# A change to a kernel

A Trainium2 kernel in Tile for eight cores. Each change is traced through the code before it is run; then its result is given, and at the end why.

## The inputs

From the reference program:

~~~python
kernel_name = 'mk_seq_postln_d2_jaxref_r8_9afc93'
~~~

The reference program's inputs, by name, type and shape, before any split over the cores:

~~~text
L0_attn_hidden_states: bfloat16 [4, 512, 256]
L0_attn_w_qkv: bfloat16 [256, 768]
L0_attn_b_qkv: bfloat16 [768]
L0_attn_w_out: bfloat16 [256, 256]
L0_attn_b_out: bfloat16 [256]
L0_ffn_amp_w: bfloat16 [256, 256]
L0_ffn_amp_b: bfloat16 [256]
L0_ffn_ph_w: bfloat16 [256, 256]
L0_ffn_ph_b: bfloat16 [256]
L0_ffn_ent_w: bfloat16 [2, 256, 1024]
L0_ffn_ent_b: bfloat16 [2, 1024]
L0_ffn_ent_pw: bfloat16 [2, 1024, 256]
L0_ffn_ent_pb: bfloat16 [2, 256]
L0_ffn_path_w: bfloat16 [2, 2, 256, 256]
L0_ffn_path_b: bfloat16 [2, 2, 256]
L0_ffn_phase: bfloat16 [2, 2, 256]
L0_ffn_ln3_g: bfloat16 [2, 256]
L0_ffn_ln3_b: bfloat16 [2, 256]
L0_ffn_ln4_g: bfloat16 [2, 256]
L0_ffn_ln4_b: bfloat16 [2, 256]
L1_attn_cos: bfloat16 [512, 16]
L1_attn_sin: bfloat16 [512, 16]
L1_attn_Wq: bfloat16 [256, 256]
L1_attn_Wk: bfloat16 [256, 256]
L1_attn_Wv: bfloat16 [256, 256]
L1_attn_Wo: bfloat16 [256, 256]
L1_ffn_W1: bfloat16 [6, 1024, 256]
L1_ffn_B1: bfloat16 [6, 1024]
L1_ffn_W2: bfloat16 [6, 256, 1024]
L1_ffn_B2: bfloat16 [6, 256]
L1_ffn_LN_G: bfloat16 [5, 256]
L1_ffn_LN_B: bfloat16 [5, 256]
~~~

## The kernel

This version passes the check below. Parts that the changes do not touch are left out, as marked.

~~~python
import math
import numpy as np
import ml_dtypes
import concourse.tile as tile
import concourse.bass as bass
from concourse import mybir
AF = mybir.ActivationFunctionType
OP = mybir.AluOpType
BF = mybir.dt.bfloat16
F32 = mybir.dt.float32
I32 = mybir.dt.int32
AX = mybir.AxisListType
def input_shard_spec():
    return {"L0_attn_hidden_states": (("core_a", "core_b"), None, None)}
def _tables():
# ... lines 16 to 24 left out
        for half in range(2):
# ... lines 26 to 47 left out
    ident = np.eye(128)
# ... lines 49 to 51 left out
    hsel = np.zeros((128, 8))
    for h in range(8):
        hsel[16 * h:16 * h + 16, h] = 1.0
    e0 = np.zeros((128, 256))
    e0[0] = 1.0
    cst = np.concatenate([ident, bd, hsel, e0], axis=1)
# ... lines 58 to 61 left out
def kernel(tc, ins, outs):
    nc = tc.nc
    T = _tables()
    tbl = {k: nc.inline_tensor(v, name="tbl_" + k) for k, v in T.items()}
    out = outs[0]
    I = {k: v for k, v in ins.items()}
    from contextlib import ExitStack
    with ExitStack() as es:
# ... lines 70 to 72 left out
        def C(shape, name, dt=BF):
            return cpool.tile(shape, dt, name=name)
        def W(shape, tag, dt=BF, bufs=2):
            return wpool.tile(shape, dt, name=tag, tag=tag, bufs=bufs)
        def PA(name, shape=(128, 512), dt=F32):
            return psum.tile(list(shape), dt, name=name, tag="A", bufs=4)
        def PB(name, shape=(128, 512), dt=F32):
            return psum.tile(list(shape), dt, name=name, tag="B", bufs=2)
        alt = [0]
        def PD(name, shape=(128, 512), dt=F32):
            return psum.tile(list(shape), dt, name=name, tag="D", bufs=1)
        def PX(name, shape=(128, 512), dt=F32):
            return psum.tile(list(shape), dt, name=name, tag="C", bufs=1)
        def PC(name, shape=(128, 512), dt=F32):
            alt[0] += 1
            return PD(name, shape, dt) if alt[0] % 2 else PX(name, shape, dt)
        pid_sp = nc.sync.partition_id()
        hb_sp = pid_sp % 2
        pid_v = nc.vector.partition_id()
        hb_v = pid_v % 2
        x = I["L0_attn_hidden_states"]
        xT = C([128, 2, 512], "xT")
# ... lines 95 to 104 stand in the diff
        e0 = cst[:, 264:520]
        tk = C([128, 512], "tk")
        nc.sync.dma_start(out=tk[:], in_=tbl["tk"][:, :])
        tq = C([128, 256], "tq")
        nc.sync.dma_start(out=tq[:], in_=tbl["tq"][bass.ds(hb_sp * 128, 128), :])
        msk = C([128, 2, 64], "msk")
        nc.sync.dma_start(out=msk[:], in_=tbl["mask"][bass.ds(hb_sp * 128, 128), :].rearrange("p (a b) -> p a b", b=64))
        warm = C([128, 272], "warm")
        nc.vector.memset(warm[:], 0.0)
        wact = C([128, 2], "wact", F32)
        nc.vector.memset(wact[:], 0.0)
        wqa = C([128, 2, 16, 32], "wqa")
        wka = C([128, 2, 16, 32], "wka")
# ... lines 118 to 121 left out
        va = C([128, 4, 16, 17], "va")
        nc.gpsimd.memset(va[:, :, :, 16:17], 1.0)
        nc.gpsimd.memset(wb[0:1, 0, :, 28:29], 1.0)
        def augment(eng, dk, dq, src):
            n = dk.shape[1]
            rep = lambda d, lo, w: src[:, :, lo:lo + w].unsqueeze(2).to_broadcast([d.shape[0], n, 2, w])
            swp = dk[:, :, 20:28].rearrange("p n (r c) -> p n r c", r=2)
            eng.tensor_copy(out=dk[:, :, 0:12], in_=src[:, :, 20:32])
            eng.tensor_copy(out=dk[:, :, 12:20].rearrange("p n (r c) -> p n r c", r=2), in_=rep(dk, 16, 4))
            eng.tensor_copy(out=swp[:, :, :, 0:2], in_=rep(dk, 18, 2))
            eng.tensor_copy(out=swp[:, :, :, 2:4], in_=rep(dk, 16, 2))
            eng.tensor_copy(out=dq[:, :, 0:12], in_=src[:, :, 4:16])
# ... lines 134 to 142 stand in the diff
            nonlocal r0
            nc.gpsimd.dma_start(out=rows[r0:r0 + n, :], in_=ap)
            R[key] = r0
            r0 += n
        bvap = I["L0_attn_b_qkv"].rearrange("(a h c) -> a h c", a=2, h=8)[:, :, 32:48]
# ... lines 148 to 154 stand in the diff
        addrows("amp_b", I["L0_ffn_amp_b"].rearrange("(a p) -> a p", p=128), 2)
        addrows("ph_b", I["L0_ffn_ph_b"].rearrange("(a p) -> a p", p=128), 2)
        for nm in ("ln3_g", "ln3_b", "ln4_g", "ln4_b"):
            addrows(nm, I["L0_ffn_" + nm].rearrange("l (a p) -> (l a) p", p=128), 4)
        rws = C([128, 5, 256], "rws")
        nc.gpsimd.memset(rws[:], 0.0)
        entpb = C([1, 2, 256], "entpb")
        nc.gpsimd.dma_start(out=entpb[:], in_=I["L0_ffn_ent_pb"][None, :, :])
        addrows("LN_G", I["L1_ffn_LN_G"].rearrange("l (a p) -> (l a) p", p=128), 10)
        addrows("LN_B", I["L1_ffn_LN_B"].rearrange("l (a p) -> (l a) p", p=128), 10)
        addrows("B1", I["L1_ffn_B1"].rearrange("i (t p) -> (i t) p", p=128), 48)
        addrows("B2", I["L1_ffn_B2"].rearrange("i (t p) -> (i t) p", p=128), 12)
        def load_w(key, kt, n, eng=nc.sync, ap=None):
            t = C([128, kt, n], "w_" + key)
            a = I[key] if ap is None else ap
            eng.dma_start(out=t[:], in_=a.rearrange("(k p) f -> p k f", p=128))
# ... lines 171 to 175 left out
        wout = load_w("L0_attn_w_out", 2, 256)
        ampw = load_w("L0_ffn_amp_w", 2, 256)
        phw = load_w("L0_ffn_ph_w", 2, 256)
        entT, entp = [], []
        pathT = [[None, None], [None, None]]
        for l in range(2):
# ... lines 182 to 184 left out
            entp.append(t)
            for p in range(2):
                pathT[l][p] = load_wT(f"path{l}{p}", I["L0_ffn_path_w"][l, p], 2, 256)
        wq1 = load_wT("q1", I["L1_attn_Wq"], 2, 256)
        wk1 = load_wT("k1", I["L1_attn_Wk"], 2, 256)
        wv1 = load_wT("v1", I["L1_attn_Wv"], 2, 256)
        wo1 = load_wT("o1", I["L1_attn_Wo"], 2, 256)
        w1T, w2T = [], []
        for i in range(6):
            w1T.append(load_wT(f"f1_{i}", I["L1_ffn_W1"][i], 2, 1024))
            w2T.append(load_wT(f"f2_{i}", I["L1_ffn_W2"][i], 8, 256))
        mhalf = C([128, 1], "mhalf", F32)
        nc.vector.memset(mhalf[:], -0.5)
        negone = C([128, 1], "negone", F32)
        nc.vector.memset(negone[:], -1.0)
        stats = []
        for i in range(4):
            st = C([128, 9], f"stat{i}", F32)
# ... lines 203 to 218 stand in the diff
            for k in range(2):
                nc.tensor.matmul(pv[:], xT[:, k, 128 * kb:128 * kb + 128], wqkv[:, k, :].rearrange("p (h c) -> p h c", c=48)[:, :, 32:48], start=(k == 0), stop=(k == 1))
            nc.scalar.copy(out=va[:, kb, :, 0:16], in_=pv[:].rearrange("p (h c) -> p h c", c=16))
        kT = C([128, 4, 512], "kT")
        qT = C([128, 4, 256], "qT")
        bcol = C([128, 8], "bcol", F32)
        def qk(t):
            pk = PX("pk")
            if t == 0:
                pbias = PA("pbias", (128, 8))
                for u in range(8):
                    nc.tensor.matmul(pbias[:, u:u + 1], wb[:, u // 4, 4 * (u % 4):4 * (u % 4) + 4, :].rearrange("p h c -> p (h c)"), e0[:, 0:1], start=True, stop=True)
                nc.vector.tensor_copy(out=bcol[:], in_=pbias[:])
            for k in range(2):
                nc.tensor.matmul(pk[:], wka[:, k, 4 * t:4 * t + 4, :].rearrange("p h c -> p (h c)"), xT[:, k, :], start=(k == 0), stop=(k == 1))
            pq = PD("pq", (128, 256))
            for k in range(2):
                nc.tensor.matmul(pq[:], wqa[:, k, 4 * t:4 * t + 4, :].rearrange("p h c -> p (h c)"), xqT[:, k, :], start=(k == 0), stop=(k == 1))
            nc.vector.scalar_tensor_tensor(out=kT[:, t, :], in0=pk[:], scalar=bcol[:, t:t + 1], in1=tk[:], op0=OP.add, op1=OP.mult)
            nc.vector.scalar_tensor_tensor(out=qT[:, t, :], in0=pq[:], scalar=bcol[:, 4 + t:5 + t], in1=tq[:], op0=OP.add, op1=OP.mult)
        def attention(po, fill):
            groups = [("A", 0, 0), ("A", 0, 1), ("A", 1, 0), ("A", 1, 1), ("A", 2, 0), ("A", 2, 1), ("A", 3, 0), ("B", 0), ("A", 3, 1), ("B", 1)]
            ps, pt = {}, {}
            def mm(o, j, t, kb):
                return lambda: nc.tensor.matmul(o, kT[32 * j:32 * j + 32, t, 128 * kb:128 * kb + 128], qT[32 * j:32 * j + 32, t, 0:256 - 64 * kb], start=True, stop=True, tile_position=(32 * j, 0))
            def scores(g):
# ... lines 245 to 247 left out
                for u in range(2):
                    if g[0] == "A":
                        j = 2 * g[2] + u
                        for kb, lo, n in ((0, 0, 256), (1, 256, 192), (3, 448, 64)):
                            todo[u].append(mm(tiles[u][:, lo:lo + n], j, g[1], kb))
                    else:
                        j = 2 * g[1] + u
                        for t in range(4):
                            todo[u].append(mm(tiles[u][:, 128 * t:128 * t + 128], j, t, 2))
                for a, b in zip(*todo):
                    a()
                    b()
            def exps(g):
                p = W([128, 2, 512], "p" + g[0], bufs=4 if g[0] == "A" else 2)
                pt[g] = p
                for u in range(2):
# ... lines 264 to 286 stand in the diff
            def edge(tt, first):
                nc.tensor.matmul(po[tt][:], warm[:, 0:128], warm[:].rearrange("p (h c) -> p h c", c=17), start=first, stop=not first)
            edge(0, True)
            edge(1, True)
            scores(groups[0])
            fill(-1)
            for i, g in enumerate(groups):
                exps(g)
                if i + 1 < len(groups):
                    scores(groups[i + 1])
                if i:
                    pv(groups[i - 1])
                fill(i)
# ... lines 300 to 336 stand in the diff
                nc.tensor.matmul(pc0[:], colb[:, R["bv"] + k:R["bv"] + k + 1], wout[:, k, :], start=(k == 0), stop=False)
            for k in range(2):
# ... lines 339 to 362 stand in the diff
                    nc.tensor.matmul(pw[:, 128 * ft:128 * ft + 128], pbm[:, i:i + 1], ident, start=(p == 0), stop=(p == 1))
            nc.vector.tensor_copy(out=rws[0:1, 3 + l, :], in_=pw[:])
        po = [PB("po0", (128, 16, 17)), PB("po1", (128, 16, 17))]
        qk(0)
        def fill(i):
            if i == -1:
# ... lines 369 to 385 stand in the diff
        def resid(py, zT, tt, stop=False):
            for k in range(2):
                nc.tensor.matmul(py[:, 128 * k:128 * k + 128], zT[:, k, 128 * tt:128 * tt + 128], ident, start=False, stop=stop and k == 1)
        def lin(py, zT, w, tt, start=False, stop=True):
            for k in range(2):
                nc.tensor.matmul(py[:, 0:256], zT[:, k, 128 * tt:128 * tt + 128], w[:, k, :], start=start and k == 0, stop=stop and k == 1)
        lnc = [0]
        def ln_stats(py):
            st = stats[lnc[0] % 4]
            lnc[0] += 1
            nc.vector.bn_stats(st[:, 0:6], py[:, 0:256])
            mv = W([128, 2], "mv", F32, 4)
            nc.vector.bn_aggr(mv[:], st[:])
            rs = W([128, 1], "rs", F32, 4)
            nc.gpsimd.tensor_tensor(rs[:], mv[:, 1:2], mhalf[:], OP.pow)
            return mv, rs
        def ln_final(py, dst):
            mv, rs = ln_stats(py)
            nc.vector.tensor_scalar(dst, py[:, 0:256], mv[:, 0:1], rs[:], OP.subtract, OP.mult)
        def ln_T(py, dstT, g=None, b=None, both_v=False):
            mv, rs = ln_stats(py)
            yc = W([128, 256], "yc", bufs=3)
            nc.vector.tensor_scalar(yc[:], py[:, 0:256], mv[:, 0:1], None, OP.subtract)
            dg = W([128, 128], "dg", bufs=3)
            nc.vector.tensor_scalar(dg[:], ident, rs[:], None, OP.mult)
            pt = PC("pt", (128, 2, 128))
            for k in range(2):
                nc.tensor.matmul(pt[:, k, :], yc[:, 128 * k:128 * k + 128], dg[:], start=True, stop=True)
            if g is None:
                nc.scalar.copy(out=dstT, in_=pt[:])
            else:
                for k in range(2):
                    if k == 0 and not both_v:
                        nc.scalar.activation(dstT[:, k, :], pt[:, k, :], AF.Identity, bias=b[k], scale=g[k])
                    else:
                        nc.vector.tensor_scalar(dstT[:, k, :], pt[:, k, :], g[k], b[k], OP.mult, OP.add)
        def transp(xn, dstT):
            pt = PC("ptb", (128, 2, 128), BF)
# ... lines 424 to 593 stand in the diff
~~~

## The check

Each version is built for the chip and then run in the instruction-level simulator with its race detector on. The run must end, and the outputs must be finite and agree with the reference within bounds. A version can fail by a data race, a semaphore race, a deadlock, NaN or inf, wrong values, a read of memory that it has not written, or a refusal by the build. The simulator fills memory that was never written with NaN and refuses most reads of bytes that still belong to an earlier tile. Tile gives a tile its slot at its first write; tiles of one tag take their slots in the order in which the code first writes them, while other ready work may be reordered; a deadlock over slots is found when the kernel is built.

## Change 1, to the kernel above

~~~diff
--- before.py
+++ after.py
@@ -95,10 +95,13 @@
         nc.sync.dma_start(out=xT[:], in_=x[0, :, :], transpose=True)
         wqkv = C([128, 2, 768], "wqkv")
         nc.scalar.dma_start(out=wqkv[:], in_=I["L0_attn_w_qkv"].rearrange("(k p) f -> p k f", p=128))
+        rows3 = C([32, 128], "rows3")
+        nc.vector.memset(rows3[:], 0.0)
+        nc.gpsimd.dma_start(out=rows3[0:8, :], in_=I["L0_ffn_phase"].rearrange("l p (a f) -> (l p a) f", f=128))
         bq = C([1, 768], "bq")
         nc.gpsimd.dma_start(out=bq[:], in_=I["L0_attn_b_qkv"][None, :])
         cst = C([128, 520], "cst")
-        nc.scalar.dma_start(out=cst[:], in_=tbl["cst"][:, :])
+        nc.sync.dma_start(out=cst[:], in_=tbl["cst"][:, :])
         ident = cst[:, 0:128]
         bdm = cst[:, 128:256]
         hsel = cst[:, 256:264]
@@ -134,9 +137,7 @@
             eng.tensor_copy(out=dq[:, :, 12:28].rearrange("p n (r c) -> p n r c", r=4), in_=src[:, :, 0:4].unsqueeze(2).to_broadcast([dq.shape[0], n, 4, 4]))
         augment(nc.gpsimd, wb[0:1, 0], wb[0:1, 1], bq[:].rearrange("p (h c) -> p h c", c=48))
         rows = C([128, 128], "rows")
-        rows3 = C([32, 128], "rows3")
         nc.gpsimd.memset(rows[:], 0.0)
-        nc.gpsimd.memset(rows3[:], 0.0)
         R = {}
         r0 = 0
         def addrows(key, ap, n):
@@ -148,7 +149,6 @@
         nc.gpsimd.dma_start(out=rows[0:2, :].rearrange("a (h c) -> a h c", c=16), in_=bvap)
         R["bv"] = 0
         r0 = 2
-        nc.gpsimd.dma_start(out=rows3[0:8, :], in_=I["L0_ffn_phase"].rearrange("l p (a f) -> (l p a) f", f=128))
         nc.gpsimd.dma_start(out=rows3[8:16, :], in_=I["L0_ffn_path_b"].rearrange("l p (a f) -> (l p a) f", f=128))
         addrows("ent_b", I["L0_ffn_ent_b"].rearrange("l (a p) -> (l a) p", p=128), 16)
         addrows("b_out", I["L0_attn_b_out"].rearrange("(a p) -> a p", p=128), 2)
@@ -203,16 +203,45 @@
             nc.vector.memset(st[:, 6:8], 0.0)
             nc.vector.memset(st[:, 8:9], 256e-5)
             stats.append(st)
-        ALL = {mybir.EngineType.PE, mybir.EngineType.Activation, mybir.EngineType.DVE}
+        cols = C([128, 160], "cols", F32)
+        ph0 = C([128, 16], "ph0", F32)
+        ph1 = C([128, 8], "ph1", F32)
+        modc = C([128, 8], "modc", F32)
+        pbm = C([128, 8], "pbm")
+        dgm = C([128, 8, 128], "dgm")
+        MAG = 12582912.0
+        SQ2 = math.sqrt(2.0)
+        def mod_angle():
+            pr = PD("pr3", (128, 32), BF)
+            nc.tensor.transpose(pr[:], rows3[:], ident[0:32, 0:32])
+            nc.vector.tensor_scalar(ph0[:], pr[:, 0:16], math.pi / 4, None, OP.add)
+            nc.vector.tensor_scalar(ph1[:], ph0[:, 0:8], 1.0 / (2 * math.pi), MAG, OP.mult, OP.add)
+            nc.vector.tensor_scalar(ph1[:], ph1[:], -MAG, -2 * math.pi, OP.add, OP.mult)
+            nc.vector.tensor_tensor(ph1[:], ph0[:, 0:8], ph1[:], OP.add)
+            nc.vector.tensor_scalar(ph1[:], ph1[:], 3.141592, -3.141592, OP.min, OP.max)
+        def mod_sin():
+            nc.scalar.activation(modc[:], ph1[:], AF.Sin)
+            nc.scalar.activation(wact[:, 1:2], wact[:, 0:1], AF.Exp)
+        def mod_rest():
+            pr = PD("pr4", (128, 32), BF)
+            nc.tensor.transpose(pr[:], rows3[:], ident[0:32, 0:32])
+            nc.vector.tensor_copy(out=cols[:, 128:160], in_=pr[:])
+            nc.vector.tensor_scalar(modc[:], modc[:], SQ2, None, OP.mult)
+            nc.vector.tensor_tensor(pbm[:], modc[:], cols[:, 136:144], OP.mult)
+            for i in range(8):
+                nc.gpsimd.tensor_scalar(dgm[:, i, :], ident, modc[:, i:i + 1], None, OP.mult)
+        ALL = {mybir.EngineType.PE, mybir.EngineType.Activation, mybir.EngineType.DVE, mybir.EngineType.Pool}
         man = ExitStack()
         man.enter_context(tc.manual_schedule(engines=ALL))
         pwm = PD("pwm", (128, 256))
         for i in range(18):
             nc.tensor.matmul(pwm[:], warm[:, 0:128], warm[:, 0:256], start=True, stop=True)
-        nc.scalar.activation(wact[:, 1:2], wact[:, 0:1], AF.Exp)
+        nc.scalar.activation(wact[:, 1:2], wact[:, 0:1], AF.Silu)
         xqT = C([128, 2, 256], "xqT")
         for i, t in enumerate((3, 2, 1, 0)):
             nc.vector.tensor_copy(out=xqT[:, :, 64 * i:64 * i + 64], in_=xT[:, :, bass.ds(hb_v * 64 + 128 * t, 64)])
+        mod_angle()
+        mod_sin()
         augment(nc.vector, wka[:].rearrange("p k h c -> p (k h) c"), wqa[:].rearrange("p k h c -> p (k h) c"), wqkv[:].rearrange("p k (h c) -> p (k h) c", c=48))
         for kb in range(4):
             pv = PA("pv", (128, 256))
@@ -264,23 +293,25 @@
                     nc.scalar.activation(p[:, u, :], ps[g][u][:], AF.Exp)
                 if g[0] == "A":
                     nc.vector.tensor_tensor(p[:, :, 192:256], p[:, :, 192:256], msk[:], OP.mult)
-                    for u in range(2):
-                        nc.vector.tensor_tensor(p[:, u, 384:512], p[:, u, 384:512], msk[:].rearrange("p a b -> p (a b)"), OP.mult)
+                    pp = p[:, :, 384:512].rearrange("p u (a b) -> p u a b", a=2)
+                    nc.vector.tensor_tensor(pp, pp, msk[:].unsqueeze(1).to_broadcast([128, 2, 2, 64]), OP.mult)
                 else:
                     for u in range(2):
                         pp = p[:, u, :].rearrange("p (t c) -> p t c", t=4)[:, :, 64:128]
                         nc.vector.tensor_tensor(pp, pp, msk[:, 0:1, :].to_broadcast([128, 4, 64]), OP.mult)
             def pv(g):
                 p = pt[g]
-                for u in range(2):
-                    if g[0] == "A":
-                        h = 4 * g[1] + 2 * g[2] + u
+                if g[0] == "A":
+                    hs = [4 * g[1] + 2 * g[2] + u for u in range(2)]
+                    for u, h in enumerate(hs):
+                        nc.tensor.matmul(po[0][0:64, h, :], p[:, u, 448:512], va[:, 3, h, :], start=False, stop=False)
+                        nc.tensor.matmul(po[1][0:64, h, :], p[:, u, 384:448], va[:, 1, h, :], start=False, stop=False)
+                    for u, h in enumerate(hs):
                         nc.tensor.matmul(po[0][:, h, :], p[:, u, 0:128], va[:, 0, h, :], start=False, stop=False)
                         nc.tensor.matmul(po[0][:, h, :], p[:, u, 256:384], va[:, 1, h, :], start=False, stop=False)
-                        nc.tensor.matmul(po[0][0:64, h, :], p[:, u, 448:512], va[:, 3, h, :], start=False, stop=False)
-                        nc.tensor.matmul(po[1][0:64, h, :], p[:, u, 384:448], va[:, 1, h, :], start=False, stop=False)
                         nc.tensor.matmul(po[1][:, h, :], p[:, u, 128:256], va[:, 0, h, :], start=False, stop=False)
-                    else:
+                else:
+                    for u in range(2):
                         for t in range(4):
                             h = 4 * t + 2 * g[1] + u
                             nc.tensor.matmul(po[0][:, h, :], p[:, u, 128 * t:128 * t + 128], va[:, 2, h, :], start=False, stop=False)
@@ -300,37 +331,16 @@
             edge(1, False)
             pv(groups[-1])
             edge(0, False)
-        cols = C([128, 160], "cols", F32)
         colb = C([128, 64], "colb")
         hampb = C([128, 2], "hampb", F32)
-        ph0 = C([128, 8], "ph0", F32)
-        ph1 = C([128, 8], "ph1", F32)
-        modc = C([128, 8], "modc", F32)
-        pbm = C([128, 8], "pbm")
-        dgm = C([128, 8, 128], "dgm")
-        MAG = 12582912.0
-        SQ2 = math.sqrt(2.0)
         def col(key, i=0):
             return cols[:, R[key] + i:R[key] + i + 1]
         def prep_cols():
-            pr = PD("pr", (128, 160), BF)
+            pr = PD("pr", (128, 128), BF)
             nc.tensor.transpose(pr[:, 0:128], rows[:], ident)
-            nc.tensor.transpose(pr[:, 128:160], rows3[:], ident[0:32, 0:32])
-            nc.vector.tensor_copy(out=cols[:], in_=pr[:])
+            nc.vector.tensor_copy(out=cols[:, 0:128], in_=pr[:])
             nc.vector.tensor_copy(out=colb[:], in_=pr[:, 0:64])
             nc.vector.tensor_scalar(hampb[:], cols[:, R["amp_b"]:R["amp_b"] + 2], 0.5, None, OP.mult)
-            nc.vector.tensor_scalar(ph0[:], cols[:, 128:136], math.pi / 4, None, OP.add)
-            nc.vector.tensor_scalar(ph1[:], ph0[:], 1.0 / (2 * math.pi), MAG, OP.mult, OP.add)
-            nc.vector.tensor_scalar(ph1[:], ph1[:], -MAG, -2 * math.pi, OP.add, OP.mult)
-            nc.vector.tensor_tensor(ph0[:], ph0[:], ph1[:], OP.add)
-            nc.vector.tensor_scalar(ph0[:], ph0[:], 3.141592, -3.141592, OP.min, OP.max)
-        def prep_mod():
-            nc.scalar.activation(wact[:, 1:2], wact[:, 0:1], AF.Silu)
-            nc.scalar.activation(modc[:], ph0[:], AF.Sin)
-            nc.vector.tensor_scalar(modc[:], modc[:], SQ2, None, OP.mult)
-            nc.vector.tensor_tensor(pbm[:], modc[:], cols[:, 136:144], OP.mult)
-            for i in range(8):
-                nc.gpsimd.tensor_scalar(dgm[:, i, :], ident, modc[:, i:i + 1], None, OP.mult)
         def prep_row0():
             pc0 = PD("pc0", (1, 256))
             for k in range(2):
@@ -339,24 +349,31 @@
                 nc.tensor.matmul(pc0[:, 128 * k:128 * k + 128], colb[:, R["b_out"] + k:R["b_out"] + k + 1], ident, start=False, stop=(k == 1))
             nc.vector.tensor_copy(out=rws[0:1, 0, :], in_=pc0[:])
         weff, wpath = [C([128, 2, 256], f"we{l}") for l in range(2)], [C([128, 2, 256], f"wp{l}") for l in range(2)]
-        def prep_ent(l, dt):
-            pw = PD("pw", (128, 256))
-            for k in range(8):
+        pws = {}
+        def prep_ent(l, dt, lo=0, hi=8):
+            if lo == 0:
+                pws["e"] = PD("pw", (128, 256))
+            pw = pws["e"]
+            for k in range(lo, hi):
                 nc.tensor.matmul(pw[:], entT[l][:, k, 128 * dt:128 * dt + 128], entp[l][:, k, :], start=(k == 0), stop=(k == 7))
-            nc.vector.tensor_copy(out=weff[l][:, dt, :], in_=pw[:])
-        def prep_entb(l):
-            pw = PD("pwb", (1, 256))
-            for k in range(8):
+            if hi == 8:
+                nc.scalar.copy(out=weff[l][:, dt, :], in_=pw[:])
+        def prep_entb(l, lo=0, hi=8):
+            if lo == 0:
+                pws["b"] = PD("pwb", (1, 256))
+            pw = pws["b"]
+            for k in range(lo, hi):
                 nc.tensor.matmul(pw[:], colb[:, R["ent_b"] + 8 * l + k:R["ent_b"] + 8 * l + k + 1], entp[l][:, k, :], start=(k == 0), stop=(k == 7))
-            nc.vector.tensor_tensor(rws[0:1, 1 + l, :], pw[:], entpb[:, l, :], OP.add)
+            if hi == 8:
+                nc.vector.tensor_tensor(rws[0:1, 1 + l, :], pw[:], entpb[:, l, :], OP.add)
         def prep_path(l):
             pm = PD("pm", (128, 2, 256))
             for ct in range(2):
                 for ft in range(2):
                     for p in range(2):
                         nc.tensor.matmul(pm[:, ct, 128 * ft:128 * ft + 128], pathT[l][p][:, ft, 128 * ct:128 * ct + 128], dgm[:, 4 * l + 2 * p + ft, :], start=(p == 0), stop=(p == 1))
-            nc.vector.tensor_copy(out=wpath[l][:], in_=pm[:])
-            pw = PD("pwb", (1, 256))
+            nc.scalar.copy(out=wpath[l][:], in_=pm[:])
+            pw = PD("pwc", (1, 256))
             for ft in range(2):
                 for p in range(2):
                     i = 4 * l + 2 * p + ft
@@ -369,17 +386,21 @@
                 qk(1)
             elif i == 0:
                 qk(2)
-            elif i == 2:
+            elif i == 1:
                 qk(3)
+            elif i == 3:
+                prep_cols()
             elif i == 4:
-                prep_cols()
+                prep_row0()
+                mod_rest()
             elif i == 5:
-                prep_row0()
-            elif i in (6, 7):
-                prep_ent(0, i - 6)
+                prep_entb(0, 0, 4)
+            elif i == 6:
+                prep_entb(0, 4, 8)
+            elif i == 7:
+                prep_path(0)
         attention(po, fill)
-        prep_mod()
-        man.close()
+        nc.scalar.activation(wact[:, 1:2], wact[:, 0:1], AF.Silu)
         def bias_row(py, lhs, row):
             nc.tensor.matmul(py[:, 0:256], lhs, row, start=True, stop=False)
         e0m = e0[:, 0:128]
@@ -424,170 +445,240 @@
             for k in range(2):
                 nc.tensor.transpose(pt[:, k, :], xn[:, 128 * k:128 * k + 128], ident)
             nc.scalar.copy(out=dstT, in_=pt[:])
-        with tc.manual_schedule(engines={mybir.EngineType.Pool}):
-            x1T = C([128, 2, 256], "x1T")
+        def together(gens, fillers=()):
+            gens = list(gens)
+            fillers = list(fillers)
+            while gens:
+                for g in list(gens):
+                    if next(g, "end") == "end":
+                        gens.remove(g)
+                if fillers:
+                    f = fillers.pop(0)
+                    if f is not None:
+                        f()
+            for f in fillers:
+                if f is not None:
+                    f()
+        def ln_gen(py, dstT, g=None, b=None):
+            st = stats[lnc[0] % 4]
+            lnc[0] += 1
+            nc.vector.bn_stats(st[:, 0:6], py[:, 0:256])
+            mv = W([128, 2], "mv", F32, 4)
+            nc.vector.bn_aggr(mv[:], st[:])
+            rs = W([128, 1], "rs", F32, 4)
+            nc.gpsimd.tensor_tensor(rs[:], mv[:, 1:2], mhalf[:], OP.pow)
+            yield
+            yc = W([128, 256], "yc", bufs=3)
+            nc.vector.tensor_scalar(yc[:], py[:, 0:256], mv[:, 0:1], None, OP.subtract)
+            yield
+            dg = W([128, 128], "dg", bufs=3)
+            nc.vector.tensor_scalar(dg[:], ident, rs[:], None, OP.mult)
+            pt = PC("pt", (128, 2, 128))
+            for k in range(2):
+                nc.tensor.matmul(pt[:, k, :], yc[:, 128 * k:128 * k + 128], dg[:], start=True, stop=True)
+            yield
+            if g is None:
+                nc.scalar.copy(out=dstT, in_=pt[:])
+            else:
+                nc.scalar.activation(dstT[:, 0, :], pt[:, 0, :], AF.Identity, bias=b[0], scale=g[0])
+                nc.vector.tensor_scalar(dstT[:, 1, :], pt[:, 1, :], g[1], b[1], OP.mult, OP.add)
+            yield
+        x1T = C([128, 2, 256], "x1T")
+        def out_proj(tt):
+            py = PB2("py", (128, 256))
+            bias_row(py, e0m, rws[:, 0, :])
+            resid(py, xqT, tt)
+            rec = W([128, 16, 1], "rec", F32)
+            nc.vector.reciprocal(rec[:], po[tt][:, :, 16:17])
+            o = W([128, 16, 16], "o")
+            nc.vector.tensor_tensor(o[:], po[tt][:, :, 0:16], rec[:].to_broadcast([128, 16, 16]), OP.mult)
+            yield
+            of = o[:].rearrange("p h c -> p (h c)")
+            pt = PC("ptb", (128, 2, 128), BF)
+            for k in range(2):
+                nc.tensor.transpose(pt[:, k, :], of[:, 128 * k:128 * k + 128], ident)
+            oT = W([128, 2, 128], "oT")
+            nc.scalar.copy(out=oT[:], in_=pt[:])
+            yield
+            lin(py, oT, wout, 0)
+            yield from ln_gen(py, x1T[:, :, 128 * tt:128 * tt + 128])
+        def PB2(name, shape):
+            return PA(name, shape)
+        ent = lambda l, dt: (lambda: prep_ent(l, dt))
+        together([out_proj(1), out_proj(0)], [None, None, ent(0, 0), None, None, None])
+        hT = C([128, 2, 256], "hT0")
+        def gates(f):
+            pp = PA("pp", (128, 256))
+            for k in range(2):
+                nc.tensor.matmul(pp[:], phw[:, k, 128 * f:128 * f + 128], x1T[:, k, :], start=(k == 0), stop=(k == 1))
+            th = W([128, 256], "th", F32)
+            nc.scalar.activation(th[:], pp[:], AF.Tanh, bias=col("ph_b", f))
+            wr = W([128, 256], "wr", F32)
+            nc.vector.tensor_scalar(wr[:], th[:], 0.75, -2.0, OP.is_gt, OP.mult)
+            nc.vector.scalar_tensor_tensor(out=wr[:], in0=th[:], scalar=0.25, in1=wr[:], op0=OP.add, op1=OP.add)
+            yield
+            pa = PA("pa", (128, 256))
+            for k in range(2):
+                nc.tensor.matmul(pa[:], ampw[:, k, 128 * f:128 * f + 128], x1T[:, k, :], start=(k == 0), stop=(k == 1))
+            u = W([128, 256], "u")
+            nc.scalar.activation(u[:], pa[:], AF.Tanh, bias=hampb[:, f:f + 1], scale=0.5)
+            yield
+            sn = W([128, 256], "sn")
+            nc.scalar.activation(sn[:], wr[:], AF.Sin, scale=3.141592)
+            nc.vector.tensor_scalar(u[:], u[:], 1.0, SQ2 / 2, OP.add, OP.mult)
+            yield
+            nc.vector.tensor_tensor(hT[:, f, :], u[:], sn[:], OP.mult)
+            yield
+        together([gates(0), gates(1)], [None, ent(0, 1)])
+        def ffn_stage(tt, l, stage, src, dst):
+            key = "ln3" if stage == 0 else "ln4"
+            py = PB("py", (128, 256))
+            bias_row(py, e0m, rws[:, 1 + l + 2 * stage, :])
+            resid(py, src, tt)
+            lin(py, src, weff[l] if stage == 0 else wpath[l], tt)
+            yield from ln_gen(py, dst[:, :, 128 * tt:128 * tt + 128], [col(key + "_g", 2 * l + k) for k in range(2)], [col(key + "_b", 2 * l + k) for k in range(2)])
+        work = {
+            (0, 0): [ent(1, 0)],
+            (0, 1): [ent(1, 1)],
+            (1, 0): [lambda: prep_path(1)],
+            (1, 1): [],
+        }
+        work[(0, 1)].append(lambda: prep_entb(1))
+        for l in range(2):
+            for stage in range(2):
+                nT = C([128, 2, 256], f"hT{l}_{stage}")
+                together([ffn_stage(tt, l, stage, hT, nT) for tt in range(2)], work[(l, stage)])
+                hT = nT
+        x2T = C([128, 2, 256], "x2T")
+        def ln2(tt):
+            py = PB("py", (128, 256))
+            for k in range(2):
+                nc.tensor.matmul(py[:, 128 * k:128 * k + 128], hT[:, k, 128 * tt:128 * tt + 128], ident, start=True, stop=False)
+                nc.tensor.matmul(py[:, 128 * k:128 * k + 128], x1T[:, k, 128 * tt:128 * tt + 128], ident, start=False, stop=True)
+            yield from ln_gen(py, x2T[:, :, 128 * tt:128 * tt + 128])
+        nc.scalar.activation(wact[:, 1:2], wact[:, 0:1], AF.Exp)
+        v1 = W([128, 2, 2, 129], "v1", bufs=1)
+        nc.gpsimd.memset(v1[:, :, :, 128:129], 1.0)
+        together([ln2(0), ln2(1)])
+        def elu1(dst, p, n):
+            ex = W([128, n], "ex", F32)
+            nc.scalar.activation(ex[:], p, AF.Exp, bias=negone[:])
+            nc.vector.scalar_tensor_tensor(out=dst, in0=ex[:], scalar=1.0, in1=p, op0=OP.min, op1=OP.max)
+        pkv = [PB("pkv0", (128, 129)), PB("pkv1", (128, 129))]
+        k1 = W([128, 2, 256], "k1", bufs=1)
+        for tt in range(2):
+            pk = PA("pk1", (128, 256))
+            nc.tensor.matmul(pk[:], e0m, e0, start=True, stop=False)
+            lin(pk, x2T, wk1, tt)
+            elu1(k1[:, tt, :], pk[:], 256)
+        for tt in range(2):
+            pv = PC("pv1", (128, 256))
+            lin(pv, x2T, wv1, tt, start=True)
+            nc.scalar.copy(out=v1[:, tt, :, 0:128], in_=pv[:].rearrange("p (a b) -> p a b", a=2))
+        for half in range(2):
             for tt in range(2):
-                rec = W([128, 16, 1], "rec", F32)
-                nc.vector.reciprocal(rec[:], po[tt][:, :, 16:17])
-                o = W([128, 16, 16], "o")
-                nc.vector.tensor_tensor(o[:], po[tt][:, :, 0:16], rec[:].to_broadcast([128, 16, 16]), OP.mult)
-                oT = W([128, 2, 128], "oT")
-                transp(o[:].rearrange("p h c -> p (h c)"), oT[:])
+                nc.tensor.matmul(pkv[half][:], k1[:, tt, 128 * half:128 * half + 128], v1[:, tt, half, :], start=(tt == 0), stop=(tt == 1))
+        kvl = C([128, 2, 129], "kvl")
+        for half in range(2):
+            nc.vector.tensor_tensor(kvl[:, half, 0:128], pkv[half][:, 0:128], bdm, OP.mult)
+            nc.vector.tensor_copy(out=kvl[:, half, 128:129], in_=pkv[half][:, 128:129])
+        every = C([128, 8, 258], "every")
+        with tc.collective(replica_groups=[list(range(8))], shared_outs=[every[:]], sems=1) as cc:
+            (recv,) = cc.sems
+            cc.remote_dma_broadcast_einops(every[:], kvl[:].rearrange("p a b -> p (a b)"), remote_sem=recv, repeat="R p f -> S p R f")
+            cc.wait_inc(recv, 16, acquire=[every[:]])
+        q1T = C([128, 2, 256], "q1T")
+        for f in range(2):
+            pq = PA("pq1", (128, 256))
+            nc.tensor.matmul(pq[:], e0m, e0, start=True, stop=False)
+            for k in range(2):
+                nc.tensor.matmul(pq[:], wq1[:, k, 128 * f:128 * f + 128], x2T[:, k, :], start=False, stop=(k == 1))
+            elu1(q1T[:, f, :], pq[:], 256)
+        kvs = C([128, 2, 136], "kvs")
+        ksum = W([128, 2, 1], "ksum", F32, 1)
+        ev = every[:].rearrange("p (a b) f -> p a b f", b=2)
+        pr_v = pid_v // 2
+        ea = ev[:, bass.ds(pr_v, 1), 0, :].rearrange("p o (a b) -> p (o a) b", a=2)
+        eb = ev[:, bass.ds(pr_v, 1), 1, :].rearrange("p o (a b) -> p (o a) b", a=2)
+        nc.vector.tensor_tensor(kvs[:, :, 0:128], ea[:, :, 0:128], eb[:, :, 0:128], OP.add)
+        nc.vector.tensor_tensor(ksum[:], ea[:, :, 128:129], eb[:, :, 128:129], OP.add)
+        for half in range(2):
+            nc.vector.tensor_scalar(kvs[:, half, 128:136], hsel, ksum[:, half, :], None, OP.mult)
+        x3T = C([128, 2, 256], "x3T")
+        def lin_out(tt):
+            pn = PA("pn", (128, 2, 136))
+            for half in range(2):
+                nc.tensor.matmul(pn[:, half, :], q1T[:, half, 128 * tt:128 * tt + 128], kvs[:, half, :], start=True, stop=True)
+            rec = W([128, 16, 1], "rec", F32)
+            den = W([128, 2, 8], "den", F32)
+            nc.vector.tensor_scalar(den[:], pn[:, :, 128:136], 1e-6, None, OP.add)
+            nc.vector.reciprocal(rec[:].rearrange("p (a h) o -> p a (h o)", a=2), den[:])
+            o = W([128, 2, 8, 16], "o1")
+            nc.vector.tensor_tensor(o[:], pn[:, :, 0:128].rearrange("p a (h c) -> p a h c", c=16), rec[:].rearrange("p (a h) o -> p a h o", a=2).to_broadcast([128, 2, 8, 16]), OP.mult)
+            yield
+            py = PB("py", (128, 256))
+            for k in range(2):
+                nc.tensor.matmul(py[:, 128 * k:128 * k + 128], x2T[:, k, 128 * tt:128 * tt + 128], ident, start=(k == 0), stop=False)
+            of = o[:].rearrange("p a h c -> p (a h c)")
+            pt = PC("ptb", (128, 2, 128), BF)
+            for k in range(2):
+                nc.tensor.transpose(pt[:, k, :], of[:, 128 * k:128 * k + 128], ident)
+            oT = W([128, 2, 128], "oT")
+            nc.scalar.copy(out=oT[:], in_=pt[:])
+            yield
+            for k in range(2):
+                nc.tensor.matmul(py[:], oT[:, k, :], wo1[:, k, :], start=False, stop=(k == 1))
+            yield from ln_gen(py, x3T[:, :, 128 * tt:128 * tt + 128])
+        nc.scalar.activation(wact[:, 1:2], wact[:, 0:1], AF.Gelu)
+        together([lin_out(0), lin_out(1)])
+        man.close()
+        psched = ExitStack()
+        psched.enter_context(tc.manual_schedule(engines={mybir.EngineType.Pool}))
+        def add_b2(z, i, tt):
+            r = W([128, 2, 128], f"xr{tt}")
+            for k in range(2):
+                nc.vector.tensor_scalar(r[:, k, :], z[:, k, :], col("B2", 2 * i + k), None, OP.add)
+            return r
+        zT = [x3T[:, :, 0:128], x3T[:, :, 128:256]]
+        x3v = [x3T[:, :, 0:128], x3T[:, :, 128:256]]
+        zR = [add_b2(zT[tt], 0, tt) for tt in range(2)]
+        allx = [C([128, 8, 256], f"allx{tt}") for tt in range(2)]
+        for i in range(6):
+            for tt in range(2):
+                z = zT[tt]
+                hid = W([128, 8, 128], "hid", bufs=4)
                 py = PB("py", (128, 256))
-                bias_row(py, e0m, rws[:, 0, :])
-                resid(py, xqT, tt)
-                lin(py, oT, wout, 0)
-                ln_T(py, x1T[:, :, 128 * tt:128 * tt + 128])
-            prep_entb(0)
-            prep_path(0)
-            prep_ent(1, 0)
-            prep_ent(1, 1)
-            prep_entb(1)
-            prep_path(1)
-            hT = C([128, 2, 256], "hT0")
-            for f in range(2):
-                pa = PA("pa", (128, 256))
-                pp = PA("pp", (128, 256))
+                for b in range(4):
+                    ph = PA("ph", (128, 2, 128))
+                    for t in range(2):
+                        for k in range(2):
+                            nc.tensor.matmul(ph[:, t, :], w1T[i][:, k, 256 * b + 128 * t:256 * b + 128 * t + 128], z[:, k, :], start=(k == 0), stop=(k == 1))
+                    for t in range(2):
+                        nc.scalar.activation(hid[:, 2 * b + t, :], ph[:, t, :], AF.Gelu, bias=col("B1", 8 * i + 2 * b + t))
+                for t in range(8):
+                    nc.tensor.matmul(py[:], hid[:, t, :], w2T[i][:, t, :], start=(t == 0), stop=False)
+                zr = zR[tt]
                 for k in range(2):
-                    nc.tensor.matmul(pa[:], ampw[:, k, 128 * f:128 * f + 128], x1T[:, k, :], start=(k == 0), stop=(k == 1))
-                for k in range(2):
-                    nc.tensor.matmul(pp[:], phw[:, k, 128 * f:128 * f + 128], x1T[:, k, :], start=(k == 0), stop=(k == 1))
-                u = W([128, 256], "u")
-                nc.scalar.activation(u[:], pa[:], AF.Tanh, bias=hampb[:, f:f + 1], scale=0.5)
-                th = W([128, 256], "th", F32)
-                nc.scalar.activation(th[:], pp[:], AF.Tanh, bias=col("ph_b", f))
-                wr = W([128, 256], "wr", F32)
-                nc.vector.tensor_scalar(wr[:], th[:], 0.75, -2.0, OP.is_gt, OP.mult)
-                nc.vector.scalar_tensor_tensor(out=wr[:], in0=th[:], scalar=0.25, in1=wr[:], op0=OP.add, op1=OP.add)
-                sn = W([128, 256], "sn")
-                nc.scalar.activation(sn[:], wr[:], AF.Sin, scale=3.141592)
-                nc.vector.tensor_scalar(u[:], u[:], 1.0, SQ2 / 2, OP.add, OP.mult)
-                nc.vector.tensor_tensor(hT[:, f, :], u[:], sn[:], OP.mult)
-            for l in range(2):
-                for stage in range(2):
-                    nT = C([128, 2, 256], f"hT{l}_{stage}")
-                    key = "ln3" if stage == 0 else "ln4"
-                    for tt in range(2):
-                        py = PB("py", (128, 256))
-                        bias_row(py, e0m, rws[:, 1 + l + 2 * stage, :])
-                        resid(py, hT, tt)
-                        lin(py, hT, weff[l] if stage == 0 else wpath[l], tt)
-                        ln_T(py, nT[:, :, 128 * tt:128 * tt + 128], [col(key + "_g", 2 * l + k) for k in range(2)], [col(key + "_b", 2 * l + k) for k in range(2)])
-                    hT = nT
-            x2T = C([128, 2, 256], "x2T")
-            for tt in range(2):
-                py = PB("py", (128, 256))
-                for k in range(2):
-                    nc.tensor.matmul(py[:, 128 * k:128 * k + 128], hT[:, k, 128 * tt:128 * tt + 128], ident, start=True, stop=False)
-                    nc.tensor.matmul(py[:, 128 * k:128 * k + 128], x1T[:, k, 128 * tt:128 * tt + 128], ident, start=False, stop=True)
-                ln_T(py, x2T[:, :, 128 * tt:128 * tt + 128])
-            def elu1(dst, p, n):
-                ex = W([128, n], "ex", F32)
-                nc.scalar.activation(ex[:], p, AF.Exp, bias=negone[:])
-                nc.vector.scalar_tensor_tensor(out=dst, in0=ex[:], scalar=1.0, in1=p, op0=OP.min, op1=OP.max)
-            pkv = [PB("pkv0", (128, 129)), PB("pkv1", (128, 129))]
-            k1 = W([128, 2, 256], "k1", bufs=1)
-            v1 = W([128, 2, 2, 129], "v1", bufs=1)
-            nc.gpsimd.memset(v1[:, :, :, 128:129], 1.0)
-            for tt in range(2):
-                pk = PA("pk1", (128, 256))
-                nc.tensor.matmul(pk[:], e0m, e0, start=True, stop=False)
-                lin(pk, x2T, wk1, tt)
-                elu1(k1[:, tt, :], pk[:], 256)
-                pv = PC("pv1", (128, 256))
-                lin(pv, x2T, wv1, tt, start=True)
-                nc.scalar.copy(out=v1[:, tt, :, 0:128], in_=pv[:].rearrange("p (a b) -> p a b", a=2))
-            for half in range(2):
-                for tt in range(2):
-                    nc.tensor.matmul(pkv[half][:], k1[:, tt, 128 * half:128 * half + 128], v1[:, tt, half, :], start=(tt == 0), stop=(tt == 1))
-            kvl = C([128, 2, 129], "kvl")
-            for half in range(2):
-                nc.vector.tensor_tensor(kvl[:, half, 0:128], pkv[half][:, 0:128], bdm, OP.mult)
-                nc.vector.tensor_copy(out=kvl[:, half, 128:129], in_=pkv[half][:, 128:129])
-            every = C([128, 8, 258], "every")
-            with tc.collective(replica_groups=[list(range(8))], shared_outs=[every[:]], sems=1) as cc:
-                (recv,) = cc.sems
-                cc.remote_dma_broadcast_einops(every[:], kvl[:].rearrange("p a b -> p (a b)"), remote_sem=recv, repeat="R p f -> S p R f")
-                cc.wait_inc(recv, 16, acquire=[every[:]])
-            q1T = C([128, 2, 256], "q1T")
-            for f in range(2):
-                pq = PA("pq1", (128, 256))
-                nc.tensor.matmul(pq[:], e0m, e0, start=True, stop=False)
-                for k in range(2):
-                    nc.tensor.matmul(pq[:], wq1[:, k, 128 * f:128 * f + 128], x2T[:, k, :], start=False, stop=(k == 1))
-                elu1(q1T[:, f, :], pq[:], 256)
-            kvs = C([128, 2, 136], "kvs")
-            ksum = W([128, 2, 1], "ksum", F32, 1)
-            ev = every[:].rearrange("p (a b) f -> p a b f", b=2)
-            pr_v = pid_v // 2
-            e0 = ev[:, bass.ds(pr_v, 1), 0, :].rearrange("p o (a b) -> p (o a) b", a=2)
-            e1 = ev[:, bass.ds(pr_v, 1), 1, :].rearrange("p o (a b) -> p (o a) b", a=2)
-            nc.vector.tensor_tensor(kvs[:, :, 0:128], e0[:, :, 0:128], e1[:, :, 0:128], OP.add)
-            nc.vector.tensor_tensor(ksum[:], e0[:, :, 128:129], e1[:, :, 128:129], OP.add)
-            for half in range(2):
-                nc.vector.tensor_scalar(kvs[:, half, 128:136], hsel, ksum[:, half, :], None, OP.mult)
-            x3T = C([128, 2, 256], "x3T")
-            for tt in range(2):
-                pn = PA("pn", (128, 2, 136))
-                for half in range(2):
-                    nc.tensor.matmul(pn[:, half, :], q1T[:, half, 128 * tt:128 * tt + 128], kvs[:, half, :], start=True, stop=True)
-                rec = W([128, 16, 1], "rec", F32)
-                den = W([128, 2, 8], "den", F32)
-                nc.vector.tensor_scalar(den[:], pn[:, :, 128:136], 1e-6, None, OP.add)
-                nc.vector.reciprocal(rec[:].rearrange("p (a h) o -> p a (h o)", a=2), den[:])
-                o = W([128, 16, 16], "o")
-                for half in range(2):
-                    nc.vector.tensor_tensor(o[:, 8 * half:8 * half + 8, :], pn[:, half, 0:128].rearrange("p (h c) -> p h c", c=16), rec[:, 8 * half:8 * half + 8, :].to_broadcast([128, 8, 16]), OP.mult)
-                oT = W([128, 2, 128], "oT")
-                transp(o[:].rearrange("p h c -> p (h c)"), oT[:])
-                py = PB("py", (128, 256))
-                for k in range(2):
-                    nc.tensor.matmul(py[:], oT[:, k, :], wo1[:, k, :], start=(k == 0), stop=False)
-                resid(py, x2T, tt, stop=True)
-                ln_T(py, x3T[:, :, 128 * tt:128 * tt + 128])
-            def add_b2(z, i, tt):
-                r = W([128, 2, 128], f"xr{tt}")
-                for k in range(2):
-                    nc.vector.tensor_scalar(r[:, k, :], z[:, k, :], col("B2", 2 * i + k), None, OP.add)
-                return r
-            zT = [x3T[:, :, 0:128], x3T[:, :, 128:256]]
-            x3v = [x3T[:, :, 0:128], x3T[:, :, 128:256]]
-            zR = [add_b2(zT[tt], 0, tt) for tt in range(2)]
-            allx = [C([128, 8, 256], f"allx{tt}") for tt in range(2)]
-            for i in range(6):
-                for tt in range(2):
-                    z = zT[tt]
-                    hid = W([128, 8, 128], "hid", bufs=4)
-                    py = PB("py", (128, 256))
-                    for b in range(4):
-                        ph = PA("ph", (128, 2, 128))
-                        for t in range(2):
-                            for k in range(2):
-                                nc.tensor.matmul(ph[:, t, :], w1T[i][:, k, 256 * b + 128 * t:256 * b + 128 * t + 128], z[:, k, :], start=(k == 0), stop=(k == 1))
-                        for t in range(2):
-                            nc.scalar.activation(hid[:, 2 * b + t, :], ph[:, t, :], AF.Gelu, bias=col("B1", 8 * i + 2 * b + t))
-                    for t in range(8):
-                        nc.tensor.matmul(py[:], hid[:, t, :], w2T[i][:, t, :], start=(t == 0), stop=False)
-                    zr = zR[tt]
-                    for k in range(2):
-                        if i == 5:
-                            nc.tensor.matmul(py[:, 128 * k:128 * k + 128], x3v[tt][:, k, :], ident, start=False, stop=False)
-                        nc.tensor.matmul(py[:, 128 * k:128 * k + 128], zr[:, k, :], ident, start=False, stop=(k == 1))
-                    if i < 5:
-                        zt = W([128, 2, 128], f"zt{tt}")
-                        ln_T(py, zt[:], [col("LN_G", 2 * i + k) for k in range(2)], [col("LN_B", 2 * i + k) for k in range(2)], both_v=True)
-                        zT[tt] = zt[:]
-                        zR[tt] = add_b2(zt, i + 1, tt)
-                    else:
-                        mine = C([128, 256], f"mine{tt}")
-                        ln_final(py, mine[:])
-                        with tc.collective(replica_groups=[list(range(8))], shared_outs=[allx[tt][:]], sems=1) as cc:
-                            (recv,) = cc.sems
-                            cc.remote_dma_broadcast_einops(allx[tt][:], mine[:], remote_sem=recv, repeat="R p f -> S p R f")
-                            cc.wait_inc(recv, 16, acquire=[allx[tt][:]])
-                        for half in range(2):
-                            tl = 3 - 2 * tt - half
-                            src = allx[tt][64 * half:64 * half + 64].rearrange("p (b h) f -> p b h f", h=2)
-                            dst = out[:, 128 * tl:128 * tl + 128, :].rearrange("b (h p) f -> p b h f", h=2)
-                            for b in range(4):
-                                nc.sync.dma_start(out=dst[:, b], in_=src[:, b])
+                    if i == 5:
+                        nc.tensor.matmul(py[:, 128 * k:128 * k + 128], x3v[tt][:, k, :], ident, start=False, stop=False)
+                    nc.tensor.matmul(py[:, 128 * k:128 * k + 128], zr[:, k, :], ident, start=False, stop=(k == 1))
+                if i < 5:
+                    zt = W([128, 2, 128], f"zt{tt}")
+                    ln_T(py, zt[:], [col("LN_G", 2 * i + k) for k in range(2)], [col("LN_B", 2 * i + k) for k in range(2)], both_v=True)
+                    zT[tt] = zt[:]
+                    zR[tt] = add_b2(zt, i + 1, tt)
+                else:
+                    mine = C([128, 256], f"mine{tt}")
+                    ln_final(py, mine[:])
+                    with tc.collective(replica_groups=[list(range(8))], shared_outs=[allx[tt][:]], sems=1) as cc:
+                        (recv,) = cc.sems
+                        cc.remote_dma_broadcast_einops(allx[tt][:], mine[:], remote_sem=recv, repeat="R p f -> S p R f")
+                        cc.wait_inc(recv, 16, acquire=[allx[tt][:]])
+                    eng = (nc.sync, nc.scalar)
+                    for half in range(2):
+                        tl = 3 - 2 * tt - half
+                        src = allx[tt][64 * half:64 * half + 64].rearrange("p (b h) f -> p b h f", h=2)
+                        dst = out[:, 128 * tl:128 * tl + 128, :].rearrange("b (h p) f -> p b h f", h=2)
+                        for h in range(2):
+                            eng[h].dma_start(out=dst[:, :, h], in_=src[:, :, h])
+        psched.close()
~~~

### Trace

1. The hunks in order.
 - Load: `rows3` gets its memset on Vector and its `[0:8]` DMA earlier; `cst` moves from the Scalar to the Sync queue.
 - The old `rows3` tile, memset and `[0:8]` DMA are removed; `[8:16]` stays.
 - `cols`, `ph0` (now 16 wide), `ph1`, `modc`, `pbm`, `dgm` move up. `mod_angle`, `mod_sin`, `mod_rest` are new, and `mod_angle` and `mod_rest` use tag D. Pool joins the manual schedule.
 - The mask multiplies are fused, and the `pv` matmuls reordered.
 - `prep_*`: split halves, ACT evacuation, and a new `fill` table.
 - `man` stays open past `lin_out`. The middle of the kernel becomes generators run by `together`.
 - `e0`/`e1` become `ea`/`eb`. The `lin_out` AP is reshaped under tag `o1`, and the output DMAs go to two queues by `h`.

2. `rows3`. Is every byte written before the early transpose? `nc.vector.memset(rows3[:], 0.0)` covers 32x128. DMAs fill rows 0-7 and then 8-15, and both stand in the code before `mod_angle()`, so the tracked read of `rows3[:]` depends on all three. The output `pr3` is (128, 32) BF, and the identity is `ident[0:32, 0:32]`. The Pool-issued DMA of rows 8-15 follows Pool's `augment`, which reads only `bq`; nothing there waits on the manual section. Closed.

3. The angle arithmetic. `ph0` holds 16 columns, of which 0:8 are the phases. `ph1` is ph0/2π+MAG, then (−MAG)·(−2π), then `ph0[:, 0:8] + ph1`, then the clamp. The old code left the result in `ph0` and this one leaves it in `ph1`; `mod_sin` reads `ph1[:]`. `mod_rest` writes `cols[:, 128:160]` before it multiplies by `cols[:, 136:144]`, which are transposed rows 8-15, the path biases. `prep_cols` now writes `cols[:, 0:128]`, so the two halves together replace the old write. Values agree.

4. Masks. `pp` is [128, 2, 2, 64]. `msk[:].unsqueeze(1)` repeats the same [2, 64] mask for both `u`, as the removed loop did. Three free dims, and both inputs start at partition 0. Same values.

5. `pv` order. Can a 64-row matmul arriving first lose data? `edge(tt, True)` writes all 272 columns of each `po` bank with `start=True` from zero `warm`, so every bit is set before any `pv`. All later writes use `start=False` and add. The Trainium skill's PSUM page says such a matmul accumulates where the bit is set. Reordering changes only the rounding. The last group is B and touches `po[0]` alone, so `edge(1, False)` before it is still right.

6. `fill`. Are the q/k columns ready? qk(0) runs before attention, qk(1) at −1, qk(2) at 0 and qk(3) at 1. Scores for t=1 are issued at i=1, t=2 at i=3 and t=3 at i=5; group B, needing all t, at i=6. `prep_cols` at 3 precedes `prep_row0` at 4, which reads `colb`. Fine.

7. The split accumulation. `prep_entb(0, 0, 4)` at i=5 opens `pwb` in D and `prep_entb(0, 4, 8)` at i=6 continues it. Does anything take D or its bank between? Only `exps`, scores and `pv` run there; `po` is tag B. The scores' tile lines are left out, but a D tile there would already contend with `qk`'s `pq`; the `pws["b"]` handle also keeps the open tile. `start` occurs only at k=0.

8. `prep_path(0)` at i=7 under in-order engines: `pm` takes D, ACT copies it to `wpath`, then `pwc` takes D. PE waits on the ACT copy. ACT stands behind exps(7), whose scores were issued on PE at i=6. `dgm` comes from Pool at i=4, which needs `modc` on DVE. All edges point backwards in the code order, so no cycle.

9. `together` with `out_proj(1), out_proj(0)`.
 - Round 1: two `py` in A, with DVE doing `rec` and `o`.
 - Round 2: `alt` gives D to tt=1 and C to tt=0, and ACT copies each `oT`.
 - Round 3: `lin`, stats and pow; then ent(0,0) takes D, freed by the `oT` copy already on ACT.
 - Round 4: `yc`.
 - Round 5: `pt` takes D (waits for the `weff` copy) and C.
 - Round 6: ACT copies; round 7 ends.
 `W` tags `yc`, `dg` (3) and `mv`, `rs` (4) exceed the two in flight. `PB2` is defined after `out_proj` but before `together` runs the body. No wait points to later code.

10. `gates`: A receives pp0, pp1, pa0, pa1. pa0 and pa1 find slots, since the `out_proj` `py` tiles were last read by `yc`. ent(0,1) at round 2 takes D after the earlier `pt` copy. `weff[0]` is then complete.

11. The FFN stages. Who fills what first? Row 1 by entb(0) at i=6; row 3 and `wpath[0]` at i=7; `weff[1]` by ent(1,0) and ent(1,1) in (0,0) and (0,1); row 2 by `prep_entb(1)` in (0,1); row 4 and `wpath[1]` by `prep_path(1)` in (1,0), ahead of (1,1). In (0,1) round 2, entb(1) takes D after ACT's `weff` copy, and DVE reads it before `dg`, so round 3's `pt` gets D. B holds two `py`, freed by `yc` before the next stage's.

12. `ln2` and the KV part. Each `ln2` half opens and closes before the next `start=True`. `v1`'s ones are set before the PE reads, and `pv1` fills columns 0:128. `pkv` tiles take B after `ln2`'s `py`; `pv1` alternates D and C. The collective issues from `kvl`, and `acquire=[every[:]]` orders the reads. DVE runs the `q1T` work first, then reads `every`; nothing that the send needs is queued after the wait. The rename to `ea`/`eb` leaves `e0` naming the constant row, and `q1T` uses that.

13. `lin_out`. The residual goes first with `start=(k == 0)`. Is columns 128:256 at k=1 adding to stale data? The k=0 start clears the bits over the whole 2 KiB bank, by the Trainium skill, so k=1 overwrites; `wo1` then adds with `start=False`. `o1` is [128, 2, 8, 16] against `rec` broadcast likewise; the order (a h c) equals head order. Right.

14. The tail. For each `half`, `dst[:, :, h]` is [64, 4, 256] and `src[:, :, h]` the same; h=0,1 cover both row halves, without overlap. The four `b` copies are replaced by two with the same (b, h) mapping. Plain DMAs are legal on Sync and Scalar. New SBUF is about 1 KiB (`o1`), small.

15. No fault was found. The riskiest spots are the D slot under four in-order engines, closed by every evacuation standing in code before D's next writer, and the `lin_out` residual's k=1 write, closed by `start=(k == 0)` clearing the whole bank. How the builder handles a collective inside a four-engine manual section is a residual uncertainty. The forecast is that the version passes.

Verdict before the run: it passes the check (chance of passing: 83 in 100).

### Result

The version passed the check.

## Why change 1 passed

A near version deadlocked:

~~~text
concourse.bass_interp.DeadlockException: Deadlock detected!
Tile pt_791 (needed by I-792, InstMatmult from kernel.py::478) is waiting for a slot of tag 'D' of pool 'ps' (bufs=1); all of that tag's slots are held by pwb_784.
If the tiles on a line above must be live at the same time, raise bufs= for their tag or give some of them another tag.
Core 0, ins I-793, InstMatmult from kernel.py::478 deadlocked waiting for instruction I-792, InstMatmult from kernel.py::478 to start in instruction I-793
Core 0, ins I-797, InstMatmult from kernel.py::478 deadlocked waiting for instruction I-793, InstMatmult from kernel.py::478 to start in instruction I-797
[cut]
~~~

From that version to this one:

~~~diff
--- before.py
+++ after.py
@@ -544,6 +544,5 @@
             (1, 1): [],
         }
-        work[(0, 0)].append(lambda: prep_entb(1, 0, 4))
-        work[(0, 1)].append(lambda: prep_entb(1, 4, 8))
+        work[(0, 1)].append(lambda: prep_entb(1))
         for l in range(2):
             for stage in range(2):
~~~

The easiest place to break was tag D, which has `bufs=1`, under a section that keeps PE, ACT, DVE and Pool in code order. `prep_entb` opens `pwb` and frees it only at `if hi == 8:`, where Vector reads it. `work[(0, 1)].append(lambda: prep_entb(1))` runs all eight matmuls and that read in one filler, so D has a reader in the code before the next `pt = PC("pt", (128, 2, 128))` wants it.

The near version split the call: `prep_entb(1, 0, 4)` in stage (0, 0) and `prep_entb(1, 4, 8)` in (0, 1). Between the halves stand `ln_gen`'s `pt` matmuls, and `PC` alternates D and C, so one of them asks for D. The message says so: `pt_791` waits for a slot of tag 'D' "held by pwb_784". The releasing read comes after that matmul in code order, and the fixed order on PE keeps the second half's matmuls behind it. The rule is the message's, together with `bufs=1` in `PD`.

The other split, `prep_entb(0, 0, 4)` and `prep_entb(0, 4, 8)`, is safe in the printed lines because `fill(5)` and `fill(6)` enclose no other `PD` or `PC` call; the lines left out of `scores` are not visible.

On a chip. No chip run of this version is shown, and a pass in the simulator leaves that open.

The trace in hindsight. The forecast was right. Step 11 decided it: entb(1) runs whole in (0,1), and Vector reads it before the next D tile. Step 7 asked the same question of the split that remains; its answer on scores rests partly on left-out lines, and its remark that a D tile there "would already contend" is a guess.

Step 10 holds: of the two `pt` tiles only tt=1's was in D, and ACT copies it before `ent(0, 1)` takes D. Steps 3 and 13 also hold on recount. 

The pass settles step 15's doubt about a collective in the four-engine section, for the build and simulator only.

To carry over. When a PSUM accumulation is split over several fillers in a section with fixed engine order, list every tile of its tag that PE first writes between its first matmul and its last; with `bufs=1` that list must be empty.
